# A change to a kernel

A Trainium2 kernel in Tile for eight cores. Each change is traced through the code before it is run; then its result is given, and at the end why.

## The inputs

From the reference program:

~~~python
kernel_name = 'mk_rec_standalone_d1_rec_r8_d2cd60'
_drawn_inputs = setup_float32
def setup_float32(seed: int=0):
    np.random.seed(seed)
    _w = jnp.asarray
    def _rec_inputs():
        import jax
        import jax.numpy as jnp
        _rk = jax.random.key(0)
        r_inputs = -7.10856e-05 + 0.999911 * jax.random.normal(jax.random.fold_in(_rk, 1), (2048, 128, 128), jnp.float32)
        return r_inputs
    r_inputs = _rec_inputs()
    def _L0_rec_setup():
        import jax, jax.numpy as jnp
        import numpy as np
        BS, F, E = (512, 128, 128)
        A, NH = (128, 2)
        key = jax.random.key(0)
        ks = jax.random.split(key, 12)
        s = 0.02
        return {'inputs': jax.random.normal(ks[0], (BS, F, E), dtype=jnp.float32), 'unary_w': jax.random.normal(ks[1], (NH, E), dtype=jnp.float32) * s, 'unary_b': jax.random.normal(ks[2], (NH,), dtype=jnp.float32) * s, 'wq_w': jax.random.normal(ks[3], (A, E), dtype=jnp.float32) * s, 'wq_b': jax.random.normal(ks[4], (A,), dtype=jnp.float32) * s, 'wk_w': jax.random.normal(ks[5], (A, E), dtype=jnp.float32) * s, 'wk_b': jax.random.normal(ks[6], (A,), dtype=jnp.float32) * s, 'wv_w': jax.random.normal(ks[7], (A, E), dtype=jnp.float32) * s, 'wv_b': jax.random.normal(ks[8], (A,), dtype=jnp.float32) * s, 'res_w': jax.random.normal(ks[9], (E, E), dtype=jnp.float32) * s, 'res_b': jax.random.normal(ks[10], (E,), dtype=jnp.float32) * s}
    _L0_rec_all = _L0_rec_setup()
    _L0_rec_in = {k: v for k, v in _L0_rec_all.items() if k in ('unary_w', 'unary_b', 'wq_w', 'wq_b', 'wk_w', 'wk_b', 'wv_w', 'wv_b', 'res_w', 'res_b')}
    del _L0_rec_all
    return {'r_inputs': r_inputs, 'L0_rec_unary_w': _L0_rec_in['unary_w'], 'L0_rec_unary_b': _L0_rec_in['unary_b'], 'L0_rec_wq_w': _L0_rec_in['wq_w'], 'L0_rec_wq_b': _L0_rec_in['wq_b'], 'L0_rec_wk_w': _L0_rec_in['wk_w'], 'L0_rec_wk_b': _L0_rec_in['wk_b'], 'L0_rec_wv_w': _L0_rec_in['wv_w'], 'L0_rec_wv_b': _L0_rec_in['wv_b'], 'L0_rec_res_w': _L0_rec_in['res_w'], 'L0_rec_res_b': _L0_rec_in['res_b']}
def setup_float32(seed=0):
    import zlib
    import numpy as np
    out = dict(_drawn_inputs(seed))
    spreads = {}
    factors = {'L0_rec_unary_b': 200.0,
     'L0_rec_wq_w': 8.0,
     'L0_rec_wq_b': 8.0,
     'L0_rec_wk_w': 8.0,
     'L0_rec_wk_b': 8.0}
    for name, (base, spread) in spreads.items():
        noise = np.random.default_rng([zlib.crc32(name.encode()), seed]).standard_normal(out[name].shape)
        drawn = base * np.exp(spread * noise) if base else spread * noise
        out[name] = jnp.asarray(drawn.astype(out[name].dtype))
    for name, factor in factors.items():
        out[name] = (out[name] * factor).astype(out[name].dtype)
    return out
def setup_inputs():
    return {k: jnp.asarray(v).astype(jnp.bfloat16) for k, v in setup_float32(0).items()}
~~~

## The kernel

This version passes the check below.

~~~python
from concourse import mybir
from concourse.libnrt import logical_to_physical_core_id, PhysicalAddress
from concourse.kernels.custom_comms.operand import get_peer_info
BF = mybir.dt.bfloat16
F32 = mybir.dt.float32
AF = mybir.ActivationFunctionType
ALU = mybir.AluOpType
AX = mybir.AxisListType
R = 16
NB = 3
CH = 2048
NG = 32
def input_shard_spec():
    return {"r_inputs": (("core_a", "core_b", "hbm"), None, None)}
def _pa(arm, rank):
    base = arm.logical - arm.logical % 8
    return PhysicalAddress.from_phys(
        logical_to_physical_core_id(base + rank, arm.node_id_4, trn_type="TRN2"), node_id=arm.node_id_4)
def kernel(tc, ins, outs):
    nc = tc.nc
    PE, DV, AC, PO = nc.tensor, nc.vector, nc.scalar, nc.gpsimd
    out = outs[0]
    x = ins["r_inputs"]
    outv = out[:, :, :].rearrange("(c r h) f e -> r c h (f e)", c=8, r=R)
    xv = x[:, :, :].flatten().rearrange("(c p f) -> p c f", p=128, f=256)
    pid = nc.sync.partition_id()
    is0 = (pid == 0)
    from contextlib import ExitStack
    with ExitStack() as es:
        P1 = es.enter_context(tc.sbuf_pool(name="const", bufs=1))
        XP = es.enter_context(tc.sbuf_pool(name="xp", bufs=6))
        TP = es.enter_context(tc.sbuf_pool(name="tp", bufs=6))
        WP = es.enter_context(tc.sbuf_pool(name="wp", bufs=2))
        MP = es.enter_context(tc.sbuf_pool(name="mp", bufs=3))
        SP = es.enter_context(tc.sbuf_pool(name="sp", bufs=4))
        PQ = es.enter_context(tc.psum_pool(name="pq", bufs=2))
        PS = es.enter_context(tc.psum_pool(name="pst", bufs=2))
        PV = es.enter_context(tc.psum_pool(name="pv", bufs=2))
        PR = es.enter_context(tc.psum_pool(name="pr", bufs=1))
        PM = es.enter_context(tc.psum_pool(name="pm", bufs=1))
        xt_in = {}
        def load_x(c):
            t = XP.tile([128, 8, 256], BF, name="x")
            for k in range(2 if c else 4):
                n = 4 if c else 2
                nc.sync.dma_start(out=t[:, k * n:(k + 1) * n, :], in_=xv[:, c * 8 + k * n:c * 8 + (k + 1) * n, :])
            xt_in[c] = t
        wraw = P1.tile([128, 4, 128], BF, name="wraw")
        load_x(0)
        for i, n in enumerate(("L0_rec_wq_w", "L0_rec_wk_w", "L0_rec_wv_w", "L0_rec_res_w")):
            nc.scalar.dma_start(out=wraw[:, i, :], in_=ins[n][:, :])
        uw = P1.tile([2, 128], BF, name="uw")
        nc.scalar.dma_start(out=uw[:], in_=ins["L0_rec_unary_w"][:, :])
        b2 = P1.tile([2, 3, 64], BF, name="b2")
        for i, n in enumerate(("L0_rec_wq_b", "L0_rec_wk_b", "L0_rec_wv_b")):
            nc.scalar.dma_start(out=b2[:, i, :], in_=ins[n][:].rearrange("(j d) -> j d", j=2))
        rbf = P1.tile([128, 128], BF, name="rbf")
        nc.scalar.dma_start(out=rbf[:], in_=ins["L0_rec_res_b"][:].rearrange("(o a) -> o a", o=1).to_broadcast([128, 128]))
        load_x(1)
        idf = P1.tile([128, 128], F32, name="idf")
        PO.memset(idf[:], 0.0)
        PO.affine_select(out=idf[:], in_=idf[:], compare_op=ALU.not_equal, fill=1.0, base=0,
                         pattern=[[-1, 128]], channel_multiplier=1)
        idb = P1.tile([128, 128], BF, name="idb")
        DV.tensor_copy(idb[:], idf[:])
        hm = P1.tile([128, 4], BF, name="hm")
        DV.memset(hm[:], 0.0)
        for c in range(4):
            DV.memset(hm[32 * c:32 * c + 32, c:c + 1], 1.0 / 64)
        ones1 = P1.tile([128, 128], BF, name="ones1")
        DV.memset(ones1[:], 1.0 / 128)
        lsel = P1.tile([2, 128], BF, name="lsel")
        DV.tensor_copy(lsel[:].rearrange("p (l m) -> p l m", l=2), idf[0:2, 0:2].unsqueeze(2).to_broadcast([2, 2, 64]))
        jsum = P1.tile([2, 128], BF, name="jsum")
        DV.memset(jsum[:], 64.0)
        c2 = P1.tile([2, 2], BF, name="c2")
        DV.tensor_scalar(out=c2[:], in0=idf[0:2, 0:2], scalar1=-0.5, scalar2=None, op0=ALU.add)
        mpj = P1.tile([128, 4, 2], F32, name="mpj")
        DV.tensor_reduce(out=mpj[:], in_=idf[:].rearrange("p (a k j) -> p a j k", a=4, j=2), axis=AX.X, op=ALU.add)
        m16 = P1.tile([128, 16], F32, name="m16")
        i4 = idf[:].rearrange("p (a k j) -> p k a j", a=4, j=2)
        DV.tensor_reduce(out=m16[:], in_=i4, axis=AX.XY, op=ALU.add)
        mask = P1.tile([128, 4, 2, 2, 64], BF, name="mask")
        m16v = m16[:].rearrange("p (g s h) -> p g s h", g=4, s=2)
        for g4 in range(4):
            DV.tensor_copy(mask[:, g4], m16v[:, g4].unsqueeze(3).to_broadcast([128, 2, 2, 64]))
        wT = P1.tile([128, 4, 128], BF, name="wT")
        pw = PQ.tile([128, 512], F32, name="pq")
        pwb = pw[:].bitcast(BF)
        for i in range(4):
            PE.transpose(pwb[:, i * 128:(i + 1) * 128], wraw[:, i, :], idb[:])
        DV.tensor_copy(wT[:].rearrange("p a b -> p (a b)"), pwb[:, 0:512])
        wqT = [wT[:, 0, 0:64], wT[:, 0, 64:128]]
        wkT = [wT[:, 1, 0:64], wT[:, 1, 64:128]]
        wvT = [wT[:, 2, 0:64], wT[:, 2, 64:128]]
        wrT = wT[:, 3, :]
        wqa = P1.tile([128, 64], BF, name="wqa")
        t64 = P1.tile([128, 64], F32, name="t64")
        DV.tensor_tensor(out=t64[:], in0=wqT[0], in1=wqT[1], op=ALU.add)
        DV.tensor_scalar(out=wqa[:], in0=t64[:], scalar1=0.5, scalar2=None, op0=ALU.mult)
        wvs = P1.tile([128, 64], BF, name="wvs")
        DV.tensor_tensor(out=t64[:], in0=wvT[0], in1=wvT[1], op=ALU.add)
        DV.tensor_scalar(out=wvs[:], in0=t64[:], scalar1=64.0, scalar2=None, op0=ALU.mult)
        pu = PM.tile([128, 512], F32, name="pm")
        pub = pu[:].bitcast(BF)
        PE.transpose(pub[:, 0:2], uw[:], idb[0:2, 0:2])
        wu = P1.tile([128, 8, 32], BF, name="wu")
        DV.memset(wu[:], 0.0)
        for s in range(8):
            DV.tensor_copy(wu[:, s, 4 * s:4 * s + 4].rearrange("p (h j) -> p h j", h=2),
                           pub[:, 0:2].unsqueeze(1).to_broadcast([128, 2, 2]))
        pb = PQ.tile([128, 512], F32, name="pq")
        brep = b2[:, 0, :].unsqueeze(1).to_broadcast([2, 2, 64])
        bq2 = P1.tile([2, 128], BF, name="bq2")
        DV.tensor_copy(bq2[:].rearrange("p (h d) -> p h d", h=2), b2[:, 0, :].unsqueeze(1).to_broadcast([2, 2, 64]))
        bk2 = P1.tile([2, 128], BF, name="bk2")
        DV.tensor_copy(bk2[:].rearrange("p (h d) -> p h d", h=2), b2[:, 1, :].unsqueeze(1).to_broadcast([2, 2, 64]))
        PE.matmul(pb[:, 0:2], lhsT=bq2[:], rhs=c2[:], start=True, stop=True)
        PE.matmul(pb[:, 2:4], lhsT=bk2[:], rhs=idb[0:2, 0:2], start=True, stop=True)
        PE.matmul(pb[:, 64:128], lhsT=lsel[:], rhs=b2[:, 2, :], start=True, stop=True)
        PE.matmul(pb[:, 128:192], lhsT=jsum[:], rhs=b2[:, 2, :], start=True, stop=True)
        bqc = P1.tile([128, 2], F32, name="bqc")
        bk = P1.tile([128, 2], F32, name="bk")
        bv = P1.tile([128, 64], F32, name="bv")
        bvs = P1.tile([128, 64], F32, name="bvs")
        DV.tensor_copy(bqc[:], pb[:, 0:2])
        DV.tensor_copy(bk[:], pb[:, 2:4])
        DV.tensor_copy(bv[:], pb[:, 64:128])
        DV.tensor_copy(bvs[:], pb[:, 128:192])
        vts = []
        for k in range(3):
            v = P1.tile([128, 16, 65], BF, name=f"v{k}")
            DV.memset(v[:, :, 64:65], 1.0)
            vts.append(v)
        slots = [P1.tile([128, 7, CH], BF, name=f"slot{i}") for i in range(NB)]
        cc = es.enter_context(tc.collective(replica_groups=[list(range(8))], shared_outs=[s[:] for s in slots], sems=2 * NB))
        arr, creds = cc.sems[:NB], cc.sems[NB:]
        mines = {}
        def exchange(r):
            mine, slot = mines.pop(r), slots[r % NB]
            for arm in tc.SwitchCoreId([mybir.EngineType.Pool], n=128):
                rank = arm.logical % 8
                if rank:
                    pi = get_peer_info(arm.pa, _pa(arm, 0))
                    if r >= NB:
                        cc.wait_inc(creds[r % NB], 1, block_collective=True)
                    cc.remote_dma(slot[:, rank - 1, :], mine[:], remote_sem=arr[r % NB], pid=pi.peer_pid,
                                  routing_id=pi.peer_routing_id, dma_engine_mask=pi.peer_dma_mask)
                else:
                    if r == 0:
                        cc.wait_entry_barrier(synchronizes=[slot[:]])
                    n = 0
                    for q in range(1, 8):
                        s = _pa(arm, q)
                        n += bin(get_peer_info(s, arm.pa).peer_dma_mask).count("1")
                        if r >= NB:
                            pi = get_peer_info(arm.pa, s)
                            m = pi.peer_dma_mask & -pi.peer_dma_mask
                            cc.remote_sem_update(creds[r % NB], pid=pi.peer_pid, routing_id=pi.peer_routing_id,
                                                 dma_engine_mask=m, release=[slot[:]])
                    cc.wait_inc(arr[r % NB], n, acquire=[slot[:]])
            for q in range(8):
                src = mine[:] if q == 0 else slot[:, q - 1, :]
                dst = outv[r, q].flatten().rearrange("(c p f) -> p c f", p=128, f=256)
                nc.sync.dma_start(out=dst, in_=src.rearrange("p (c f) -> p c f", f=256), cond=is0)
        S = {}
        def st_T(g):
            if g % 2 == 0 and g // 2 + 2 < R and g // 2 + 2 not in xt_in:
                load_x(g // 2 + 2)
            xin = xt_in[g // 2][:, (g % 2) * 4:(g % 2) * 4 + 4, :]
            d = S[g] = {}
            pt = PQ.tile([128, 512], F32, name="pq")
            ptb = pt[:].bitcast(BF)
            for r in range(2):
                for p in range(4):
                    PE.transpose(ptb[:, p * 256 + r * 128:p * 256 + (r + 1) * 128], xin[:, p, r * 128:(r + 1) * 128], idb[:])
            xt = TP.tile([128, 1024], BF, name="xt")
            AC.copy(xt[:].rearrange("p (a c r) -> p a r c", a=4, r=2), ptb.rearrange("p (a r c) -> p a r c", a=4, r=2))
            d["xt"] = xt
            px = PM.tile([128, 512], F32, name="pm")
            for p in range(4):
                for r in range(2):
                    PE.matmul(px[:, 4 * p:4 * p + 4], lhsT=xin[:, p, r * 128:(r + 1) * 128], rhs=hm[:],
                              start=(r == 0), stop=(r == 1))
            b, k = g // 4, g % 4
            if k == 0:
                S["xb", b] = TP.tile([128, 4, 4, 4], BF, name="xb", bufs=3)
            xb = S["xb", b]
            AC.copy(xb[:, :, k, :], px[:, 0:16].rearrange("p (a c) -> p a c", a=4))
            d["xb"] = xb
        def st_qb(g):
            d = S[g]
            pqb = PM.tile([128, 512], F32, name="pm")
            for h in range(2):
                PE.matmul(pqb[64 * h:64 * h + 64, 0:8].rearrange("p (a s) -> p a s", a=4), lhsT=wqa[:],
                          rhs=d["xb"][:, :, g % 4, h::2],
                          start=True, stop=True)
            qb = SP.tile([128, 2, 8], F32, name="qb")
            DV.tensor_tensor(out=qb[:], in0=pqb[:, 0:8].unsqueeze(1).to_broadcast([128, 2, 8]),
                             in1=bqc[:].unsqueeze(2).to_broadcast([128, 2, 8]), op=ALU.subtract)
            d["qb"] = qb
        def xhead(d, h):
            return d["xt"][:].rearrange("p (s h f) -> p s h f", h=2, f=64)[:, :, h, :]
        def st_Q(g):
            d = S[g]
            q = WP.tile([128, 8, 2, 64], BF, name="q")
            for j in range(2):
                pq = PQ.tile([128, 512], F32, name="pq")
                for h in range(2):
                    PE.matmul(pq[64 * h:64 * h + 64, :].rearrange("p (a b) -> p a b", b=64), lhsT=wqT[j], rhs=xhead(d, h), start=True, stop=True)
                for_in1 = d["qb"][:, j, :].unsqueeze(2).to_broadcast([128, 8, 64])
                DV.tensor_tensor(out=q[:, :, j],
                                 in0=pq[:].rearrange("p (s f) -> p s f", s=8), in1=for_in1, op=ALU.subtract)
            d["q"] = q
        def st_K(g):
            d = S[g]
            k = WP.tile([128, 8, 2, 64], BF, name="k")
            for l in range(2):
                pq = PQ.tile([128, 512], F32, name="pq")
                for h in range(2):
                    PE.matmul(pq[64 * h:64 * h + 64, :].rearrange("p (a b) -> p a b", b=64), lhsT=wkT[l], rhs=xhead(d, h), start=True, stop=True)
                AC.activation(k[:, :, l],
                              pq[:].rearrange("p (s f) -> p s f", s=8), AF.Identity, bias=bk[:, l:l + 1])
            d["k"] = k
        def st_V(g):
            d = S[g]
            v = vts[g % 3]
            xt5 = d["xt"][:].rearrange("p (s h f) -> p s h f", s=8, h=2)
            for qd in range(2):
                pq = PQ.tile([128, 512], F32, name="pq")
                for s in range(4):
                    for h in range(2):
                        c = (s * 2 + h) * 64
                        for l in range(2):
                            PE.matmul(pq[64 * l:64 * l + 64, c:c + 64], lhsT=xt5[:, qd * 4 + s, h], rhs=wvT[l],
                                      start=True, stop=True)
                DV.tensor_tensor(out=v[:, qd * 8:qd * 8 + 8, 0:64], in0=pq[:].rearrange("p (a b) -> p a b", b=64),
                                 in1=bv[:].unsqueeze(1).to_broadcast([128, 8, 64]), op=ALU.add)
            d["v"] = v
        def st_E(g, qd):
            d = S[g]
            if qd == 0:
                d["e"] = WP.tile([128, 2, 8, 128], BF, name="e")
            pst = [PS.tile([128, 512], F32, name="ps") for _ in range(2)]
            for s in range(4):
                sm = qd * 4 + s
                for h in range(2):
                    PE.matmul(pst[h][:, s * 128:(s + 1) * 128],
                              lhsT=d["k"][64 * h:64 * h + 64, sm].rearrange("p l f -> p (l f)"),
                              rhs=d["q"][64 * h:64 * h + 64, sm].rearrange("p l f -> p (l f)"),
                              start=True, stop=True)
            for h in range(2):
                AC.activation(d["e"][:, h, qd * 4:qd * 4 + 4, :].rearrange("p s n -> p (s n)"), pst[h][:], AF.Exp, scale=0.125)
        def st_Z(b):
            pz = PM.tile([128, 512], F32, name="pm")
            for sub in range(8):
                for p in range(4):
                    xt = S[4 * b + sub // 2]["xt"]
                    PE.matmul(pz[32 * p:32 * p + 32, 0:128], lhsT=wu[:, sub, :],
                              rhs=xt[:, (2 * p + sub % 2) * 128:(2 * p + sub % 2 + 1) * 128],
                              start=(sub == 0), stop=(sub == 7))
            nm = SP.tile([128, 1], F32, name="nm")
            DV.tensor_reduce(out=nm[:], in_=pz[:, 0:128], axis=AX.X, op=ALU.max, negate=True)
            ue = SP.tile([128, 128], BF, name="ue")
            us = SP.tile([128, 1], F32, name="us")
            AC.activation(ue[:], pz[:, 0:128], AF.Exp, bias=nm[:], accum_out=us[:])
            ui = SP.tile([128, 1], F32, name="ui")
            DV.reciprocal(ui[:], us[:])
            ri = SP.tile([128, 8], F32, name="ri")
            DV.tensor_scalar(out=ri[:], in0=mpj[:].rearrange("p a j -> p (a j)"), scalar1=ui[:], scalar2=None, op0=ALU.mult)
            um = WP.tile([128, 4, 2, 128], BF, name="um")
            for g4 in range(4):
                PO.tensor_tensor(out=um[:, g4], in0=mask[:, g4].rearrange("p s h f -> p s (h f)"),
                                 in1=ue[:].unsqueeze(1).to_broadcast([128, 2, 128]),
                                 op=ALU.mult)
            xbe = SP.tile([128, 64, 2], BF, name="xbe")
            DV.tensor_copy(xbe[:], S["xb", b][:].rearrange("p a g c -> p (a g c)").unsqueeze(2).to_broadcast([128, 64, 2]))
            pvs = PM.tile([128, 512], F32, name="pm")
            PE.matmul(pvs[:, 0:64], lhsT=xbe[:].rearrange("p a b -> p (a b)"), rhs=wvs[:], start=True, stop=True)
            w0 = SP.tile([128, 64], F32, name="w0")
            DV.tensor_tensor(out=w0[:], in0=pvs[:, 0:64], in1=bvs[:], op=ALU.add)
            wz = SP.tile([128, 4, 2, 64], BF, name="wz")
            DV.tensor_tensor(out=wz[:].rearrange("p a j d -> p (a j) d"), in0=w0[:].unsqueeze(1).to_broadcast([128, 8, 64]),
                             in1=ri[:].unsqueeze(2).to_broadcast([128, 8, 64]), op=ALU.mult)
            S["u", b] = (um, wz)
        def st_PV(g, hf):
            d = S[g]
            if hf == 0:
                d["tmp"] = WP.tile([128, 4, 256], BF, name="tmp")
            pvs = []
            for pp in range(2):
                p = hf * 2 + pp
                pv = PV.tile([128, 4, 65], F32, name="pv")
                pvs.append(pv)
                for r in range(2):
                    for j in range(2):
                        for c in range(4):
                            s, h = c // 2, c % 2
                            sm = 2 * p + s
                            n0 = j * 64 + r
                            PE.matmul(pv[32 * c:32 * c + 32, r * 2 + j, :], lhsT=d["e"][:, h, sm, n0:n0 + 64 - r:2],
                                      rhs=d["v"][:, sm * 2 + h, :], start=True, stop=True, tile_position=(0, 32 * c))
            ris = []
            for pp in range(2):
                ri = SP.tile([128, 4], F32, name="rinv")
                DV.reciprocal(ri[:], pvs[pp][:, :, 64])
                ris.append(ri)
            for pp in range(2):
                DV.tensor_tensor(out=d["tmp"][:, hf * 2 + pp, :].rearrange("p (a b) -> p a b", b=64), in0=pvs[pp][:, :, 0:64],
                                 in1=ris[pp][:].unsqueeze(2).to_broadcast([128, 4, 64]), op=ALU.mult)
        def st_R(g, hf):
            d = S[g]
            um, wz = S["u", g // 4]
            pr = PR.tile([128, 512], F32, name="pr")
            PE.matmul(pr[:], lhsT=ones1[:], rhs=rbf[:].unsqueeze(1).to_broadcast([128, 4, 128]), start=True, stop=False,
                      skip_group_check=True)
            p4 = pr[:].rearrange("p (q r a) -> p r q a", q=2, r=2)
            for r in range(2):
                PE.matmul(p4[:, r], lhsT=um[:, g % 4].rearrange("p s a -> p (s a)")[:, r::2],
                          rhs=wz[:, hf * 2:hf * 2 + 2].rearrange("p q j d -> p q (j d)"), start=False, stop=False,
                          skip_group_check=True)
            for pp in range(2):
                p = hf * 2 + pp
                for r in range(2):
                    PE.matmul(p4[:, r, pp], lhsT=d["xt"][:, p * 256 + r:(p + 1) * 256:2], rhs=wrT, start=False, stop=True,
                              skip_group_check=True)
            rs = SP.tile([128, 512], BF, name="rs")
            AC.copy(rs[:], pr[:])
            rd = g // 2
            if g % 2 == 0 and hf == 0:
                mines[rd] = MP.tile([128, CH], BF, name="mine")
            o0 = (g % 2) * 1024 + hf * 512
            PO.tensor_tensor(out=mines[rd][:, o0:o0 + 512], in0=rs[:],
                             in1=d["tmp"][:, hf * 2:hf * 2 + 2, :].rearrange("p a b -> p (a b)"), op=ALU.add)
        st_T(0)
        st_T(1)
        for t in range(-1, NG + 1):
            f, n, bk_ = t + 3, t + 1, t - 1
            if 0 <= n < NG:
                st_qb(n)
                st_Q(n)
            if 0 <= t < NG:
                st_E(t, 0)
            if 0 <= bk_ < NG:
                st_PV(bk_, 0)
                st_R(bk_, 0)
            if f < NG:
                st_T(f)
            if 0 <= n < NG:
                st_K(n)
            if 0 <= t < NG:
                st_E(t, 1)
            if 0 <= bk_ < NG:
                st_PV(bk_, 1)
                st_R(bk_, 1)
            if 0 <= n < NG:
                st_V(n)
            if f < NG and f % 4 == 3:
                st_Z(f // 4)
            if bk_ >= 0 and bk_ % 2 == 1:
                exchange(bk_ // 2)
~~~

## The check

Each version is built for the chip and then run in the instruction-level simulator with its race detector on. The run must end, and the outputs must be finite and agree with the reference within bounds. A version can fail by a data race, a semaphore race, a deadlock, NaN or inf, wrong values, a read of memory that it has not written, or a refusal by the build. The simulator fills memory that was never written with NaN and refuses most reads of bytes that still belong to an earlier tile. Tile gives a tile its slot at its first write; tiles of one tag take their slots in the order in which the code first writes them, while other ready work may be reordered; a deadlock over slots is found when the kernel is built. The race detector takes semaphore waits and drains, with what follows from them, as order. Queue order serves between TensorE's matmuls and transposes, except in the row-tile case below; on another engine it does not order a compute instruction's write after an earlier compute instruction's read, whatever the distance. It also counts as data races, when nothing orders them, two engines on one PSUM bank and 32-partition quadrant, reads included; two matmuls from different row tiles of one tiling mode into one bank and quadrant; and two Pool instructions in which different Q7 cores both read or both write the same 16 partitions, the cores being counted from each operand's start partition. A wait on an engine's compute instruction covers its earlier compute instructions. Most reads of SBUF or PSUM bytes last written under another tensor's name are refused, padding included.

## Change 1, to the kernel above

~~~diff
--- before.py
+++ after.py
@@ -6,9 +6,9 @@
 AF = mybir.ActivationFunctionType
 ALU = mybir.AluOpType
 AX = mybir.AxisListType
-R = 16
-NB = 3
-CH = 2048
+R = 32
+NB = 7
+CH = 1024
 NG = 32
 def input_shard_spec():
     return {"r_inputs": (("core_a", "core_b", "hbm"), None, None)}
@@ -67,8 +67,6 @@
         DV.memset(hm[:], 0.0)
         for c in range(4):
             DV.memset(hm[32 * c:32 * c + 32, c:c + 1], 1.0 / 64)
-        ones1 = P1.tile([128, 128], BF, name="ones1")
-        DV.memset(ones1[:], 1.0 / 128)
         lsel = P1.tile([2, 128], BF, name="lsel")
         DV.tensor_copy(lsel[:].rearrange("p (l m) -> p l m", l=2), idf[0:2, 0:2].unsqueeze(2).to_broadcast([2, 2, 64]))
         jsum = P1.tile([2, 128], BF, name="jsum")
@@ -133,8 +131,8 @@
             DV.memset(v[:, :, 64:65], 1.0)
             vts.append(v)
         slots = [P1.tile([128, 7, CH], BF, name=f"slot{i}") for i in range(NB)]
-        cc = es.enter_context(tc.collective(replica_groups=[list(range(8))], shared_outs=[s[:] for s in slots], sems=2 * NB))
-        arr, creds = cc.sems[:NB], cc.sems[NB:]
+        cc = es.enter_context(tc.collective(replica_groups=[list(range(8))], shared_outs=[s[:] for s in slots], sems=2 * NB + 1))
+        arr, creds, junk = cc.sems[:NB], cc.sems[NB:2 * NB], cc.sems[2 * NB]
         mines = {}
         def exchange(r):
             mine, slot = mines.pop(r), slots[r % NB]
@@ -157,7 +155,7 @@
                             pi = get_peer_info(arm.pa, s)
                             m = pi.peer_dma_mask & -pi.peer_dma_mask
                             cc.remote_sem_update(creds[r % NB], pid=pi.peer_pid, routing_id=pi.peer_routing_id,
-                                                 dma_engine_mask=m, release=[slot[:]])
+                                                 dma_engine_mask=m, release=[slot[:]] if q == 1 else [], local_sem=junk)
                     cc.wait_inc(arr[r % NB], n, acquire=[slot[:]])
             for q in range(8):
                 src = mine[:] if q == 0 else slot[:, q - 1, :]
@@ -165,7 +163,7 @@
                 nc.sync.dma_start(out=dst, in_=src.rearrange("p (c f) -> p c f", f=256), cond=is0)
         S = {}
         def st_T(g):
-            if g % 2 == 0 and g // 2 + 2 < R and g // 2 + 2 not in xt_in:
+            if g % 2 == 0 and g // 2 + 2 < NG // 2 and g // 2 + 2 not in xt_in:
                 load_x(g // 2 + 2)
             xin = xt_in[g // 2][:, (g % 2) * 4:(g % 2) * 4 + 4, :]
             d = S[g] = {}
@@ -312,12 +310,10 @@
             d = S[g]
             um, wz = S["u", g // 4]
             pr = PR.tile([128, 512], F32, name="pr")
-            PE.matmul(pr[:], lhsT=ones1[:], rhs=rbf[:].unsqueeze(1).to_broadcast([128, 4, 128]), start=True, stop=False,
-                      skip_group_check=True)
             p4 = pr[:].rearrange("p (q r a) -> p r q a", q=2, r=2)
             for r in range(2):
                 PE.matmul(p4[:, r], lhsT=um[:, g % 4].rearrange("p s a -> p (s a)")[:, r::2],
-                          rhs=wz[:, hf * 2:hf * 2 + 2].rearrange("p q j d -> p q (j d)"), start=False, stop=False,
+                          rhs=wz[:, hf * 2:hf * 2 + 2].rearrange("p q j d -> p q (j d)"), start=(r == 0), stop=False,
                           skip_group_check=True)
             for pp in range(2):
                 p = hf * 2 + pp
@@ -325,11 +321,12 @@
                     PE.matmul(p4[:, r, pp], lhsT=d["xt"][:, p * 256 + r:(p + 1) * 256:2], rhs=wrT, start=False, stop=True,
                               skip_group_check=True)
             rs = SP.tile([128, 512], BF, name="rs")
-            AC.copy(rs[:], pr[:])
-            rd = g // 2
-            if g % 2 == 0 and hf == 0:
+            DV.tensor_tensor(out=rs[:].rearrange("p (a b) -> p a b", b=128), in0=pr[:].rearrange("p (a b) -> p a b", b=128),
+                             in1=rbf[:].unsqueeze(1).to_broadcast([128, 4, 128]), op=ALU.add)
+            rd = g
+            if hf == 0:
                 mines[rd] = MP.tile([128, CH], BF, name="mine")
-            o0 = (g % 2) * 1024 + hf * 512
+            o0 = hf * 512
             PO.tensor_tensor(out=mines[rd][:, o0:o0 + 512], in0=rs[:],
                              in1=d["tmp"][:, hf * 2:hf * 2 + 2, :].rearrange("p a b -> p (a b)"), op=ALU.add)
         st_T(0)
@@ -357,5 +354,5 @@
                 st_V(n)
             if f < NG and f % 4 == 3:
                 st_Z(f // 4)
-            if bk_ >= 0 and bk_ % 2 == 1:
-                exchange(bk_ // 2)
+            if bk_ >= 0:
+                exchange(bk_)
~~~

### Trace

1. The hunks in order.
   - `R = 32`, `NB = 7`, `CH = 1024`: output view, slot count, slot width, mine width, and the modulus for slots and semaphores.
   - `ones1` and its memset are gone.
   - `sems=2 * NB + 1`, with `junk` as the last semaphore.
   - `remote_sem_update`: `release=[slot[:]]` only for q == 1, an empty list otherwise, and `local_sem=junk`.
   - `st_T`: the load limit becomes `NG // 2`.
   - `st_R`: the bias matmul is gone, `start=(r == 0)` sits on the um/wz matmuls, and a VectorE add of `rbf` replaces the ScalarE copy. One `mine` per g.
   - Loop: `exchange(bk_)` on every group.

2. Shapes. `outv` splits 2048 as c=8, r=32, h=8. `outv[r, q]` holds 8·16384 = 131072 elements, so `(c p f)` with p=128 and f=256 gives c=4. The source `p (c f)` with 1024 columns also gives 4. One group reads four 128×256 chunks, which are also 131072 elements, or 8 batches. Round g writes rows 8g..8g+7 of core q. First: rows 0..7; g=16: 128..135; g=31: 248..255. The mapping is right.

3. Input loads. A core holds 256·16384 elements, which is 128 chunks of 32768, so `load_x` has c = 0..15. c=0 and 1 are loaded first; g=0 loads 2, g=14 loads 9, g=26 loads 15. g=28 would give 16, and `g // 2 + 2 < NG // 2` stops it. With the old text `< R`, 32 would have read beyond the input; the hunk avoids that.

4. Space. Slots go from 3·7·2048·2 = 86016 to 7·7·1024·2 = 100352 bytes per partition. The other const tiles come to about 14784, XP 24576, TP 12672, WP 24576, MP 3·2048 = 6144, SP about 12160. The sum is near 194900 against about 208 KiB usable, about 17 KiB under. PSUM tags stay at 2+2+2+1+1 = 8 banks.

5. PSUM flags in `st_R`. The first matmul now writes only `p4[:, 0]`: columns 0..127 and 256..383. Does r=1, with `start=False`, add onto the previous group's data? The Trainium skill's PSUM page says a first matmul clears the written bits over the whole 2 KiB bank in the quadrants it writes. The output has 128 partitions, so all four quadrants are cleared. The r=1 matmul, columns 128..255 and 384..511, finds clear bits and overwrites. The four `wrT` matmuls then find set bits and add. All 512 columns are written once and added to once.

6. Could r=1 be placed ahead of r=0, whose columns are disjoint, so that r=0 clears bits behind it? Both write the same bank of the same `pr` tile, where Tile keeps two TensorE instructions in queue order as traced, and r=0 comes first in the code. `wrT` matmuls overlap the columns of the um/wz matmul of their r. For r=0 they follow the start matmul. For r=1, even if the r=0 `wrT` matmuls came between, nothing would clear the bits again. TensorE matmuls run in program order, and all are full-row K=128, so no row tile conflict arises.

7. The VectorE add. `in0` is fp32 in PSUM, `in1` is bf16 in SBUF broadcast over 4, and `out` is bf16 in SBUF: one PSUM input and one SBUF input, all starting at partition 0. `rbf` is 128 partitions by 128, filled by the scalar DMA with the bias repeated per partition; the column index a is the res output channel, the innermost of `(q r a)`. So `(a b)` with b=128 adds the bias per channel in each of four blocks. The old product was 128·(1/128)·bias, the same value. `ones1` has no remaining reader.

8. `rs` is now written by VectorE and read by Pool; `tmp` was already so. Tile tracks both tiles and generates the waits, including the reader of the earlier `rs` slot. `pr` has one buffer: the next group's start matmul waits for the release by this VectorE read. No cycle follows, because VectorE's add needs only earlier TensorE work.

9. `mine`. For g, hf=0 allocates and writes columns 0..511, hf=1 writes 512..1023, then `exchange(g)` runs after `st_R(bk_, 1)`. `mines.pop(r)` finds key g. With three buffers, g=3's first write waits for readers of round 0: the remote DMA on ranks 1..7 and the output DMA on rank 0. Both are already emitted. Closed.

10. Credits. Rounds 0..6 use slots 0..6 with no credit; round 7 is the first with one, round 31 uses slot 3. Rank 0 in round 7 sends seven credits on `creds[0]` and then waits on `arr[0]`; each peer waits for 1 and sends. Sends precede the blocking wait, so there is no mutual wait. `creds[0]` next rises at round 14, after rank 0 has waited for `arr[0]` of round 7, which depends on the peer's having passed its own credit wait. Increments for two rounds cannot mix. `arr[0]` of round 14 likewise follows the round 7 wait.

11. The narrowed release. Can peer 2 receive its credit while the output DMA of round 0 still reads `slot[:, 1, :]`? q=1 comes first in `range(1, 8)` and releases the entire slot, not plane 0, so its wait covers all seven output reads. That wait stands on the Pool sequencer, since DMA engines themselves never wait; the DMA page places semaphore waits on the issuing sequencer before dispatch. The updates for q = 2..7 issue from the same sequencer behind it. This needs issue order after a wait, not completion order between DMAs. The remaining doubt is whether the scheduler may lift an update with no dependency above q=1 inside the switch block; the code that decides this is not printed.

12. `junk`. No line waits on it, so no wait can be met by the wrong increment. It is index 14 of 15, apart from `arr` 0..6 and `creds` 7..13. Up to 25·7 = 175 updates reach it on rank 0. How the collective clears it at exit is left out of the text, so it stays a small open risk.

13. Entry barrier. Only r == 0 synchronizes slot 0 on rank 0, while slots 1..6 are first filled in rounds 1..6. No local instruction writes a slot, and reads of a slot follow `wait_inc(..., acquire=[slot[:]])` of its own round, so the added slots bring no earlier local access.

14. Weighing. Shapes, loads, space, PSUM bits and credit counts all close. The riskiest new access is the peers' q ≥ 2 writes into a reused slot, closed by `release=[slot[:]] if q == 1` on the first update of one in-order sequencer; reordering there would give a data race, and `junk` a lesser doubt. The forecast is that the version passes.

Verdict before the run: it passes the check (chance of passing: 74 in 100).

### Result

The version failed with a semaphore race.

~~~text
concourse.bass_interp.WorkerRaceCondition: Worker process crashed during simulation: 1 (exit code 1)
Worker 1 raised bass_rust.SemaphoreRace: Pool (I-35500) clears semaphore 115:collective_14_88 from 175 to 0 but is not ordered after these increments of it, which may then land after it:
Pool (I-3290) (incremented it to 1)
Pool (I-3291) (incremented it to 2)
Pool (I-3292) (incremented it to 3)
Pool (I-3293) (incremented it to 4)
Pool (I-3294) (incremented it to 5)
Pool (I-3295) (incremented it to 6)
Pool (I-3296) (incremented it to 7)
Pool (I-3862) (incremented it to 8)
Pool (I-7959) (i
~~~

## Trying a fix

The message says that Pool clears semaphore `collective_14_88`, index 14 and so `junk`, from 175 to 0 without being ordered after its increments; the list is cut at the fourteenth-odd entry. `local_sem=junk` makes each `remote_sem_update` raise it by 1. Rank 0 sends seven updates in each of rounds 7 to 31, and 25·7 = 175. Step 12 counted these, but took the absence of a wait as harmless. Order of issue does not order the increments before the clear: no `cc.wait_inc` announces them, so the kernel's end does not wait for them. A repair has to announce seven per credited round in rank 0's arm. Without `acquire=` or `block_collective=True` the announcement holds no engine and leaves only the wait at the end, so `junk` and the narrowed `release` stay.

~~~diff
--- before.py
+++ after.py
@@ -157,4 +157,6 @@
                             cc.remote_sem_update(creds[r % NB], pid=pi.peer_pid, routing_id=pi.peer_routing_id,
                                                  dma_engine_mask=m, release=[slot[:]] if q == 1 else [], local_sem=junk)
+                    if r >= NB:
+                        cc.wait_inc(junk, 7)
                     cc.wait_inc(arr[r % NB], n, acquire=[slot[:]])
             for q in range(8):
~~~

All 175 increments are then announced, and the wait for announced counts at the kernel's end puts them before the clear. On rank 0 no intermediate wait on `junk` arises, so no uncounted increment can race with one there. Ranks 1 to 7 announce nothing on it, and the join pads them. The remaining risks are how that padding and an announcement with no buffers are handled. A pass is more likely than not. Chance of passing: 79 in 100.

The patched version was refused by the build.

~~~text
AssertionError: wait_inc needs a buffer in acquire= or acquire_for_writing=, or must execute (block_collective=True): otherwise nothing waits for the increment
~~~

### A second try, on top of the first

The run shows that the first patch fell short, not that its cause was wrong: nothing was simulated, because the build refused `cc.wait_inc(junk, 7)`. The assertion says that the call needs a buffer in `acquire=` or `acquire_for_writing=`, or `block_collective=True`. The added line named neither. Passing `acquire=[slot[:]]` would let reads wait for 7, 14 and so on, and later updates, issued on Pool without waiting for those reads, could race with such waits. A wait executed on Pool is ordered before all that follows it. A blocking wait in every round would hold Pool 25 times; one is enough if it counts everything. In round `R - 1`, after the last seven updates, the total is 7·(32 − 7) = 175, the value that the race message gave.

~~~diff
--- before.py
+++ after.py
@@ -157,6 +157,6 @@
                             cc.remote_sem_update(creds[r % NB], pid=pi.peer_pid, routing_id=pi.peer_routing_id,
                                                  dma_engine_mask=m, release=[slot[:]] if q == 1 else [], local_sem=junk)
-                    if r >= NB:
-                        cc.wait_inc(junk, 7)
+                    if r == R - 1:
+                        cc.wait_inc(junk, 7 * (R - NB), block_collective=True)
                     cc.wait_inc(arr[r % NB], n, acquire=[slot[:]])
             for q in range(8):
~~~

Pool on rank 0 executes one wait that counts all 175 increments of `junk`, so the clear follows them, and no increment is left uncounted. The updates complete without help from anything behind the wait, so it cannot deadlock. New is a padding of 175 in one step at the join on ranks 1 to 7. That weighs less than the closed count. Chance of passing: 80 in 100.

The patched version passed the check.

The run confirms that one executed wait for 175 orders the clear; it was not run on a chip. The patch cures the fault and keeps `junk`, but holds Pool once in rank 0's last round. Dropping `local_sem=junk` is another place, untested. "cut at the fourteenth-odd entry" is false: the cut falls in the ninth. "leaves only the wait at the end" failed at the build. "A repair has to announce seven per credited round" is too narrow: one announcement of 175 passed.

## Why change 1 failed

The rule, settled for eight cores, is that the kernel's end waits for every announced count; nothing printed makes it wait for any other. In the passing kernel the update names no `local_sem`, and every requested semaphore goes into a `wait_inc`.

On a chip only the checker objects as far as the printed lines show: no printed line waits on `junk`, and no output depends on its count. A late increment leaving a nonzero value behind is not run.

The trace in hindsight. Step 12 reached the place and misjudged it. It said "No line waits on it, so no wait can be met by the wrong increment", treating a missing waiter as safety. The check lists a semaphore race as a failure. `junk` comes from `cc.sems` beside `arr` and `creds`; searching for its uses shows `local_sem=junk` and no `wait_inc`. That should have made the semaphore race the main risk rather than "a small open risk".

Step 10 is false in "Sends precede the blocking wait": `cc.wait_inc(arr[r % NB], n, acquire=[slot[:]])` holds no engine. The order there comes through `acquire=` and `release=`.

Step 8 is false in "VectorE's add needs only earlier TensorE work": it also needs the DMA that fills `rbf` and a free `rs` slot, which the Pool add of four `rs` tiles earlier gives back.

Step 4's parts add to 195264, not "near 194900", still about 17 KiB under.

Step 11's doubt about updates with an empty release also stands in the patched version, which the simulator accepted.

To carry over. When a change lets a semaphore of the collective gain counts, as a new `local_sem` does, check that `wait_inc` calls announce that semaphore's full count, because a count with no waiter is still unordered against the final clear.
